# A change to a kernel

A Trainium2 kernel in raw Bass. Each change is traced through the code before it is run; then its result is given, and at the end why.

## The inputs

From the reference program:

~~~python
kernel_name = 'mk_perceiver_d2_seqx_r4_4034c3'
~~~

The reference program's inputs, by name, type and shape:

~~~text
x: float32 [2, 64, 1024]
ctx_4096: float32 [2, 1024, 1024]
L0_xattn_W_lin1: float32 [128, 512]
L0_xattn_b_lin1: float32 [128]
L0_xattn_W_lin2: float32 [128, 512]
L0_xattn_b_lin2: float32 [128]
L0_xattn_W_conv1: float32 [64, 128]
L0_xattn_W_conv2: float32 [128, 128]
L0_xattn_W_conv3: float32 [64, 256]
L0_attn_wq: float32 [1024, 1024]
L0_attn_wk: float32 [1024, 1024]
L0_attn_wv: float32 [1024, 1024]
L0_attn_wo: float32 [1024, 1024]
L0_ffn_W_base: float32 [1024, 1024]
L0_ffn_b_base: float32 [1024]
L0_ffn_W_gate: float32 [8, 1024]
L0_ffn_W_thr: float32 [1024]
L0_ffn_b_thr: float32 [1]
L0_ffn_A_w: float32 [8, 16, 1024]
L0_ffn_B_w: float32 [8, 1024, 16]
L1_xattn_Wq: float32 [1024, 4096]
L1_xattn_Wk: float32 [1024, 512]
L1_xattn_Wv: float32 [1024, 512]
L1_xattn_Wo: float32 [4096, 1024]
L1_attn_wq: float32 [4096, 1024]
L1_attn_wk: float32 [1024, 1024]
L1_attn_wv: float32 [1024, 1024]
L1_attn_wo: float32 [1024, 4096]
L1_ffn_router_weight: float32 [64, 1024]
L1_ffn_router_bias: float32 [64]
L1_ffn_expert_bias: float32 [64, 1024]
~~~

## The kernel

This version passes the check below. Parts that the changes do not touch are left out, as marked.

~~~python
from contextlib import ExitStack
import concourse.bass as bass
from concourse import mybir
F32 = mybir.dt.float32
F16 = mybir.dt.float16
I32 = mybir.dt.int32
U32 = mybir.dt.uint32
ALU = mybir.AluOpType
ACT = mybir.ActivationFunctionType
AX = mybir.AxisListType
P = 128
B, C, N = 2, 64, 1024
NBLK = N // P
METHODS = 4
KW = 10
GP = 12
GROWS = GP * KW
BP = 2 * GP
BCOLS = BP * KW
BODIES = -(-N // BP)
TAIL_NEW = N - (BODIES - 1) * BP
RUNS = 2 * B
OUTC = (64, 128)
# ... lines 24 to 27 left out
CHUNK = 4096
SLOTS = 3
ARENA = 18960
# ... lines 31 to 38 left out
AGROUPS = 4
# ... lines 40 to 42 left out
def build(nc, a, out, stop=None):
    ctx = ExitStack()
    with ctx:
        def sb(name, shape, dt):
            return ctx.enter_context(nc.sbuf_tensor(name, shape, dt))
        def sem(name):
            return ctx.enter_context(nc.semaphore(name))
# ... lines 50 to 52 left out
        ident = sb("ident", [P, P], F32)
        identh = sb("identh", [P, P], F16)
        ring = sb("ring", [P, SLOTS, CHUNK], F32)
        keysT = sb("keysT", [P, 4, B * KV], F32)
        vals = sb("vals", [P, B * NBLK, 512], F32)
        small = sb("small", [P, 64], F32)
        bstat = sb("bstat", [P, BODIES, 6], F32)
        arena = sb("arena", [P, ARENA], F32)
        used = [0]
        def take(n, dt=F32):
            lo = used[0]
            used[0] += n
            assert used[0] <= ARENA, used[0]
            return arena[:, lo:lo + n]
        FSW = N + 12
# ... lines 68 to 79 left out
        fs = take(2 * FSW).rearrange("p (t n) -> p t n", t=2)
        fc_off = used[0]
        fc = take(2 * N).rearrange("p (t n) -> p t n", t=2)
        fsr_off = used[0]
        fsr = take(NBLK * METHODS * C).rearrange("p (k c) -> p k c", c=C)
        fn = take(NBLK * P).rearrange("p (k c) -> p k c", k=NBLK)
        f0 = take(N)
        hc_off = used[0]
# ... lines 88 to 100 stand in the diff
        def place(n, *dims):
            lo = spot[0]
            spot[0] += n
            assert spot[0] <= ARENA, spot[0]
            return arena[:, lo:lo + n]
# ... lines 106 to 161 left out
        wconv3 = sb("wconv3", [P, 2, 64], F32)
        wp = [sb(f"wp{l}", [P, 2, OUTC[l]], F32) for l in range(2)]
        wc = [sb(f"wc{l}", [P, 2, OUTC[l]], F32) for l in range(2)]
# ... lines 165 to 167 left out
        ps_s = ctx.enter_context(nc.psum_tensor("ps_s", [P, 2, 2, 512], F32))
        ps_pt = ctx.enter_context(nc.psum_tensor("ps_pt", [P, 2, 512], F32))
        ps_o = ctx.enter_context(nc.psum_tensor("ps_o", [P, 512], F32))
# ... lines 171 to 173 left out
        ps_h, ps_f = ps_s[:, 1, 0], ps_s[:, 1, 1]
        y_ps = (ps_vh[:], ps_f)
        x_bank = (ps_o, ps_vh)
        proj_bank = (ps_o[:], ps_h)
        keys_d = dram("keys_d", (64, P))
        feat_d = [dram(f"feat_d{l}", (P, N)) for l in range(2)]
# ... lines 180 to 195 stand in the diff
                     "ctx2": arena[:, fs_off:fs_off + CHUNK], "ctx3": ring[:, 2, :]}
        FIRST = ["xk", "ctx0", "xv", "ctx1", "ctx2", "ctx3"]
        stream_row = {nm: i for i, nm in enumerate(["xk", "xv", "ctx0", "ctx1", "ctx2", "ctx3"]
                                                   + [n for n in WEIGHTS if n not in ("xk", "xv")])}
        loads = {nm: (i % SLOTS, 16 * (i // SLOTS + 1)) for i, nm in enumerate(WEIGHTS)}
# ... lines 201 to 212 left out
        def run_of(layer, b):
            return 2 * layer + b
        @block.sync
        def _(sp):
            sp.dma_start(coord, a["coords"]).then_inc(S["coord_in"], 16)
            sp.dma_start(x[:], a["x"]).then_inc(S["x_in"], 16)
            for dst, src in ((ident[:], "ident"), (identh[:], "identh"), (lower[:], "lower"),
# ... lines 220 to 222 left out
                sp.dma_start(dst, a[src]).then_inc(S["const_in"], 16)
            def stream(lo, hi):
                for i in range(lo, hi):
                    if i >= SLOTS:
                        sp.wait_ge(*used_at(WEIGHTS[i - SLOTS]))
                    else:
                        sp.wait_ge(S["ctx_ps"], 32)
                    sp.dma_start(ring[:, i % SLOTS, :], a["wstream"][stream_row[WEIGHTS[i]]]).then_inc(slot_in[i % SLOTS], 16)
            def sorted_in(r):
# ... lines 232 to 249 stand in the diff
                        sp.dma_start(fc[64 * h:64 * h + 64, t, :],
# ... lines 251 to 260 stand in the diff
                sp.dma_start(ctx_place[nm], a["wstream"][stream_row[nm]]).then_inc(S[nm + "_in"], 16)
# ... lines 262 to 274 stand in the diff
                sp.wait_ge(S["out_done"], 16)
                return
            sp.wait_ge(S["x1_ready"], 1)
            for dst, src in ((cosn, a["cosn"]), (sinn, a["sinn"]), (causal, a["causal"]), (wgate, a["wgate"]),
                             (lora_b, a["lora_b"]), (bbase, a["bbase"].partition_broadcast(P)),
                             (bthr, a["bthr"].partition_broadcast(P))):
                sp.dma_start(dst, src).then_inc(S["late_in"], 16)
            stream(SLOTS, WEIGHTS.index("sq0") + 3)
            sp.wait_ge(S["x_ready"], 3)
            for dst, src in ((samebatch, a["samebatch"]), (wroute, a["wroute"]), (ebias[0:64, :], a["ebias"]),
                             (rbias, a["rbias"].partition_broadcast(P))):
                sp.dma_start(dst, src).then_inc(S["late2_in"], 16)
            stream(WEIGHTS.index("sq0") + 3, len(WEIGHTS))
            n = {"x2": 1, "x3": 2, "x4": 3, "x5": 4}.get(stop, 5)
            sp.wait_ge(S["x_ready"], n)
            sp.dma_start(out, x[:]).then_inc(S["out_done"], 16)
            sp.wait_ge(S["out_done"], 16)
        CONSTS = 16 * 12
        LATE, LATE2 = 16 * 7, 16 * 4
        def scatter(pool, r, j):
            layer, b = divmod(r, B)
            m, k = divmod(j, NBLK)
            if j == 0 and layer == 0:
                pool.wait_ge(S["rank_ready"], b + 1)
                pool.wait_ge(S["fnT_ev"], 2)
            elif j == 0:
                pool.wait_ge(S["fnT_ev"], 3 + b)
            col = (m * B + b) * NBLK + k
            pool.indirect_dma_start(
                out=sorted_d[r], out_offset=bass.IndirectOffsetOnAxis(ap=rowidx[:, col:col + 1], axis=0),
                in_=fn[:, k, 64 * b:64 * b + 64], in_offset=None).then_inc(scattered[r], 16)
# ... lines 306 to 311 left out
        def xt_body(pool, base, t, par):
            u = base + t
            par = par if not isinstance(t, int) else u % 2
            if not isinstance(t, int) or u >= 2:
                pool.wait_ge(S["v_done"], u - 1)
            dst = xt[:, par, :, :].rearrange("p t (n k) -> p t n k", k=KW)
            if isinstance(t, int) and t == 0:
                nc.gpsimd.tensor_tensor(dst[:, :, 0:5, :], fh, centre(0, 5), ALU.subtract)
                nc.gpsimd.tensor_tensor(dst[:, :, 5:BP, :], win(t, 5, BP - 5), centre(5, BP - 5), ALU.subtract)\
                    .then_inc(S["xt_ready"], 1)
            else:
                n0 = n0_of(t)
                nc.gpsimd.tensor_tensor(dst, win(t, n0, BP), centre(n0, BP), ALU.subtract).then_inc(S["xt_ready"], 1)
        def norm_half(pool, base, t, par, g):
            u = base + t
            par = par if not isinstance(t, int) else u % 2
            if True:
                pool.wait_ge(S["recip_ready"], 2 * u + g + 1)
                pr = p_sb[0:GROWS, par].rearrange("p (f g k) n -> p f g k n", f=2, g=2)[:, :, g]
                sums = rsum[0:GROWS, par, 1].rearrange("p (f g k) -> p f g k", f=2, g=2)[:, :, g]
# ... lines 332 to 334 left out
        def _(pool):
# ... lines 336 to 338 left out
            def powers(n, rows=P):
                pool.wait_ge(S["pow_ready"], n)
                nc.gpsimd.tensor_tensor(small[0:rows, 2:3], small[0:rows, 1:2], small[0:rows, 8:9], ALU.pow)\
                    .then_inc(S["pow_done"], 1)
            powers(1)
            pool.wait_ge(S["ln_ready"], 1)
            pool.dma_start(feat_d[0], f0).then_inc(S["feat_out0"], 16)
# ... lines 346 to 354 left out
            for r in range(RUNS):
                layer, b = divmod(r, B)
                pool.wait_ge(S["fsT_ev"], 4 * (r + 1))
                pool.wait_ge(S["fh_ready"], r + 1)
                pool.wait_ge(S["fc_in"], 64 * (r + 1))
# ... lines 360 to 367 stand in the diff
                    if not isinstance(t, int) or t + 3 < BODIES:
                        xt_body(pool, base, t + 3, 1 - par)
                    if not isinstance(t, int) or t + 1 < BODIES:
                        norm_half(pool, base, t + 1, 1 - par, 0)
                if r + 1 < RUNS:
# ... lines 373 to 376 left out
                else:
                    step(0, p0)
                    with pool.Fori(1, BODIES - 4, 2) as t:
                        step(t, p1)
# ... lines 381 to 390 stand in the diff
            def normalise(n):
                pool.wait_ge(S["g_recip"], n + 1)
                pr = (gp if n < AGROUPS else sp_)[:, n % 2]
                nc.gpsimd.tensor_tensor(pr, pr, gsum[:, n % 2, 3, :].unsqueeze(2).broadcast_to([P, 4, P]), ALU.mult)\
# ... lines 395 to 404 left out
        def ctx_chunk(pe, c):
# ... lines 406 to 411 left out
            for j in range(8):
                g = 8 * c + j
                if g >= 2:
                    pe.wait_ge(S["ctx_ev"], g - 1)
# ... lines 416 to 418 left out
                    pe.wait_ge(S["xv_in"], 16)
                for k in range(KT):
                    if j < 4:
                        mm = nc.tensor.matmul(bank, wk[:, k, q * P:(q + 1) * P], cx[:, k, :], start=k == 0, stop=k == KT - 1)
# ... lines 423 to 442 stand in the diff
            pe.wait_ge(S["ln_ready"], 1)
            for h in range(2):
                if h:
                    pe.wait_ge(S["fnT_ev"], h)
                for k in range(4):
                    mm = nc.tensor.transpose(ps_f[:, k * P:(k + 1) * P], f0[:, (4 * h + k) * P:(4 * h + k + 1) * P], ident[:])
                mm.then_inc(S["fnT_ps"], 1)
            ctx_chunk(pe, 0)
            pe.wait_ge(S["key_ready"], 1)
            pe.wait_ge(S["fnT_ev"], 2)
            nc.tensor.transpose(ps_f[0:64, 0:P], key[:].bitcast(F32), ident[:]).then_inc(S["keyT_ps"], 1)
            for c in range(1, 4):
                ctx_chunk(pe, c)
            for l in range(2):
                O = OUTC[l]
                bank = ps_s[:, 0, l]
                for t in range(2):
                    nc.tensor.matmul(bank[:, t * P:t * P + O], wlin_n[:, l, t * P:(t + 1) * P], wconv[l][:], start=True, stop=True)
                bank = (ps_pt[:, 0], ps_pt[:, 1])[l]
                for t in range(2):
                    nc.tensor.matmul(bank[:, t * P:t * P + O], wlin_c[:, l, t * P:(t + 1) * P], wconv[l][:], start=True, stop=True)
                mm = nc.tensor.matmul(bank[0:O, 256:257], wconv[l][:], blin[:, l:l + 1], start=True, stop=True)
# ... lines 465 to 484 stand in the diff
                    pe.wait_ge(S["xt_ready"], u + 1)
                    if not st or u >= 2:
                        pe.wait_ge(S["exp_done"], 2 * u - 2)
                    for half in range(2):
                        q = slice(64 * half, 64 * half + 64)
# ... lines 490 to 498 left out
                def values(t, par):
                    u = base + t
                    st = isinstance(t, int)
                    pe.wait_ge(S["xt_ready"], u + 1)
                    if not st or u >= 1:
                        pe.wait_ge(S["v_ev"], u)
                    if not st or t >= 3:
                        pe.wait_ge(S["h_read"], u - 2)
                    elif r:
                        pe.wait_ge(S["h_read"], base)
                    for g in range(2):
                        for k in range(2):
                            mm = nc.tensor.transpose(ps_v[0:GROWS, g, k * P:(k + 1) * P],
                                                     xt[:, par, k, g * GROWS:(g + 1) * GROWS], identh[:])
                    mm.then_inc(S["v_done"], 1)
# ... lines 514 to 521 stand in the diff
                    for h in range(4):
                        mm = nc.tensor.transpose(ps_pt[0:GROWS, g, h * GROWS:(h + 1) * GROWS],
                                                 p_sb[0:GROWS, par, 4 * (h % 2) + 2 * g + h // 2, :],
                                                 ident[0:GROWS, 0:GROWS])
                    mm.then_inc(S["t_done"], 1)
                def attend(t, par):
                    u = base + t
                    st = isinstance(t, int)
                    pe.wait_ge(S["v_ev"], u + 1)
                    if not st or u >= 1:
                        pe.wait_ge(S["o_ev"], u)
                    for g in range(2):
                        pe.wait_ge(S["pt_ev"], 2 * u + g + 1)
# ... lines 535 to 540 left out
                def project(t, par):
                    u = base + t
                    st = isinstance(t, int)
                    pe.wait_ge(S["o_ev"], u + 1)
                    pe.wait_ge(S["v_ev"], base + BODIES if st and t >= BODIES - 2 else u + 3)
                    if not st or u >= 1:
                        pe.wait_ge(S["h_read"], u)
                    for k in range(2):
# ... lines 549 to 567 stand in the diff
                step(0, p0)
                step(1, p1)
                step(2, p0)
                with pe.Fori(3, BODIES - 2, 2) as t:
                    step(t, p1)
                    step(t + 1, p0)
# ... lines 574 to 593 stand in the diff
                pe.wait_ge(S["hn_ready"], n + 1)
                for h in range(2):
                    for k in range(4):
                        mm = nc.tensor.transpose(ps_pt[:, h, k * P:(k + 1) * P], hn[:, (4 * h + k) * P:(4 * h + k + 1) * P], ident[:])
# ... lines 598 to 794 left out
            nc.tensor.transpose(ps_pt[0:64, 0, 0:P], route[:, 4, :], ident[:]).then_inc(S["routeT_ps"], 1)
# ... lines 796 to 800 left out
        def _(act):
            for h in range(2):
                act.wait_ge(S["fnT_ps"], h + 1)
                nc.scalar.copy(fn[:, 4 * h:4 * h + 4, :], ps_f.rearrange("p (k c) -> p k c", k=4)).then_inc(S["fnT_ev"], 1)
            for g in range(32):
                c, j = divmod(g, 8)
                if g == 8:
                    act.wait_ge(S["keyT_ps"], 1)
                    nc.scalar.copy(keycol[:], ps_f[0:64, 0:P]).then_inc(S["keycol_ready"], 1)
                act.wait_ge(S["ctx_ps"], g + 1)
                bank = (ps_o[:], ps_h)[g % 2]
                if j < 4:
                    lo = (c // 2) * KV + (c % 2) * 512
                    dst = keysT[:, j, lo:lo + 512]
                else:
                    dst = vals[:, 4 * c + j - 4, :]
                nc.scalar.copy(dst, bank).then_inc(S["ctx_ev"], 1)
            act.wait_ge(S["wp_ps"], 1)
            for l in range(2):
                O = OUTC[l]
                for t in range(2):
                    nc.scalar.copy(wp[l][:, t, :], ps_s[:, 0, l, t * P:t * P + O])
# ... lines 823 to 851 stand in the diff
                    st = isinstance(t, int)
                    act.wait_ge(S["v_done"], u + 1)
                    if not st or u >= 2:
                        act.wait_ge(S["pv_done"], u - 1)
                    nc.scalar.copy(vs_sb[0:GROWS, par, :, :], ps_v[0:GROWS, :, 0:256]).then_inc(S["v_ev"], 1)
                def exponentials(t, par, g):
                    u = base + t
                    st = isinstance(t, int)
# ... lines 860 to 867 left out
                    e.then_inc(S["exp_done"], 1)
                def outputs_out(t, par):
                    u = base + t
                    st = isinstance(t, int)
                    act.wait_ge(S["pv_done"], u + 1)
                    if not st or u >= 2:
                        act.wait_ge(S["w_done"], u - 1)
                    nc.scalar.copy(o_sb[:, par, :, :], ps_o[:, 0:2 * BCOLS].rearrange("p (t n) -> p t n", t=2))\
                        .then_inc(S["o_ev"], 1)
                p0 = base % 2
# ... lines 878 to 889 stand in the diff
                step(0, p0)
                step(1, p1)
                step(2, p0)
# ... lines 893 to 898 stand in the diff
            if stop == "x1":
                return
            def tokens_out(n):
                for h in range(2):
                    act.wait_ge(S["hT_ps"], 2 * n + h + 1)
                    nc.scalar.copy(hT[:, 4 * h:4 * h + 4, :], heads(ps_pt[:, h], P)).then_inc(S["hT_ev"], 1)
            def proj_out(nm, dst, rows=P):
# ... lines 906 to 908 left out
                src = proj_bank[g % 2][0:rows, 0:w]
                if len(dst.shape) == 4:
                    src = src.rearrange("p (h b n) -> p h b n", h=dst.shape[1], b=dst.shape[2])
                nc.scalar.copy(dst, src).then_inc(S["proj_ev"], 1)
            def turn_out(nm, dst):
                n = TURNS.index(nm)
                act.wait_ge(S["turn_ps"], n + 1)
                src = ps_pt[:, n % 2]
                src = src.rearrange("p (h b n) -> p h b n", h=4, b=B) if len(dst.shape) == 4 else heads(src, P)
                nc.scalar.copy(dst, src).then_inc(S["turn_ev"], 1)
# ... lines 919 to 925 left out
            def group_turn_out(n):
# ... lines 927 to 929 left out
                nc.scalar.copy((gpT if n < AGROUPS else spT)[:, n % 2], heads(ps_pt[:, n % 2], P)).then_inc(S["g_tev"], 1)
            def group_out(n):
                act.wait_ge(S["g_pv"], n + 1)
                if n < AGROUPS:
                    q = slice(64 * (n % 2), 64 * (n % 2) + 64)
                    dst = aoT[q, 4 * (n // 2):4 * (n // 2) + 4, :]
                    src = heads(proj_bank[n % 2][q, :], P)
                else:
                    dst = soT[:, 4 * (n - AGROUPS):4 * (n - AGROUPS) + 4, :]
                    src = heads(proj_bank[n % 2], P)
                nc.scalar.copy(dst, src).then_inc(S["g_oev"], 1)
# ... lines 941 to 961 left out
            nc.scalar.copy(loraT, ps_pt[:, 0, 0:P]).then_inc(S["gateT_ev"], 1)
# ... lines 963 to 981 left out
            def x_turn_out(n):
                for j in range(3):
# ... lines 984 to 987 left out
                    if j < 2:
                        nc.scalar.copy(xpT[:, n % 2, 4 * j:4 * j + 4, :], heads(ps_pt[:, m % 2], P)).then_inc(S["t_tev"], 1)
                    else:
                        nc.scalar.copy(xpT[0:64, n % 2, 8, :], ps_pt[0:64, m % 2, 0:P]).then_inc(S["t_tev"], 1)
            def x_out(n):
# ... lines 993 to 995 left out
                nc.scalar.copy(soT[:, h0:h0 + 2, 64 * b:64 * b + 64], heads(x_bank[n % 2][:, 0:P], 64)).then_inc(S["t_oev"], 1)
            def tail_out(c):
                act.wait_ge(S["tail_ps"], c + 1)
                nc.scalar.copy(xtail[:, 8 * c:8 * c + 8, :], heads(x_bank[c % 2][:], 64)).then_inc(S["tail_ev"], 1)
# ... lines 1000 to 1027 left out
            nc.scalar.copy(rT[0:64, :], ps_pt[0:64, 0, 0:P]).then_inc(S["routeT_ev"], 1)
        @block.vector
        def _(dve):
            chain = [0]
            def link(ins):
                chain[0] += 1
                ins.then_inc(S["vchain"], 1)
# ... lines 1035 to 1045 stand in the diff
            link(V.memset(expo[:], 0x20000000))
            dve.wait_ge(S["coord_in"], 16)
            cv = coord.rearrange("p i (b k) -> p (i b) k", b=B)
            link(V.tensor_reduce(ext[:, 0, :], cv, AX.X, ALU.max))
            V.tensor_reduce(ext[:, 1, :], cv, AX.X, ALU.min, negate=True).then_inc(S["minmax_ready"], 1)
# ... lines 1051 to 1054 left out
            V.tensor_scalar(f0, x[:], small[:, 0:1], small[:, 2:3], ALU.subtract, ALU.mult).then_inc(S["ln_ready"], 1)
# ... lines 1056 to 1121 left out
            for b in range(B):
# ... lines 1123 to 1135 left out
                V.tensor_copy(small[:, 24:25], small[:, 8:9]).then_inc(S["keyrow_free"], 1)
                dve.wait_ge(S["keyrow_free"], b + 1)
                bc = [cnt[:, i, :].rearrange("p (m b k) -> p b m k", m=METHODS, b=B)[:, b] for i in range(3)]
                rk = ranks[:].rearrange("p (m b k) -> p b m k", m=METHODS, b=B)[:, b]
                ro = rankoff[:].rearrange("p (m b k) -> p b m k", m=METHODS, b=B)[:, b]
                ri = rowidx[:].rearrange("p (m b k) -> p b m k", m=METHODS, b=B)[:, b]
                link(V.tensor_tensor(rk, bc[0], bc[1], ALU.add))
# ... lines 1143 to 1166 stand in the diff
                    dve.wait_ge(S["s_done"], u + 1)
                    if not st or u >= 2:
                        dve.wait_ge(S["exp_done"], 2 * u - 2)
                    V.tensor_reduce(negmax[0:GROWS, par, 0, :],
                                    ps_s[0:GROWS, par, :, 0:4 * GROWS].rearrange("p g (h n) -> p g h n", h=4),
# ... lines 1172 to 1175 left out
                def sums(t, par, g):
                    u = base + t
                    st = isinstance(t, int)
                    if not st or u >= 2:
                        dve.wait_ge(S["norm_done"], 2 * u - 3 + g)
                    dve.wait_ge(S["exp_done"], 2 * u + g + 1)
                    i, o = (rsum[0:GROWS, par, w].rearrange("p (f g k) -> p f g k", f=2, g=2)[:, :, g] for w in range(2))
                    V.reciprocal(o, i).then_inc(S["recip_ready"], 1)
                def probs_out(t, par, g):
                    u = base + t
                    st = isinstance(t, int)
# ... lines 1187 to 1189 left out
                    V.tensor_copy(pt_sb[0:GROWS, par, 4 * g:4 * g + 4, :],
                                  ps_pt[0:GROWS, g, 0:4 * GROWS].rearrange("p (h n) -> p h n", h=4)).then_inc(S["pt_ev"], 1)
                def add_centre(t, par):
# ... lines 1193 to 1195 left out
                    if isinstance(t, int) and t == 0:
                        dve.wait_ge(S["hc_ready"], 2 * r + 2)
                    hcw = bass.AP(tensor=arena, offset=hc_off + n0, ap=[[ARENA, O], [1, BP], [0, KW]])
                    hv = hs[0:O, par, :].rearrange("p (n k) -> p n k", k=KW)
                    V.tensor_tensor(hv, ps_hg[0:O, :].rearrange("p (n k) -> p n k", k=KW), hcw, ALU.add)\
                        .then_inc(S["h_read"], 1)
                def statistics(t, par):
# ... lines 1203 to 1205 left out
                    dve.wait_ge(S["h_read"], u + 1)
# ... lines 1207 to 1210 left out
                    last = V.tensor_reduce(bass.AP(tensor=arena, offset=mx_off + n0, ap=[[ARENA, O], [1, BP]]), hv,
                                           AX.X, ALU.max)
                    if tail:
                        last.then_inc(S["stats_ready"], 1)
# ... lines 1215 to 1233 stand in the diff
                step(1, p1)
                step(2, p0)
                with dve.Fori(3, BODIES - 2, 2) as t:
                    step(t, p1)
# ... lines 1238 to 1266 stand in the diff
            norm_stats(P, bstat[:, 0:2, :])
            link(V.tensor_scalar(mx, f0, small[:, 0:1], small[:, 2:3], ALU.subtract, ALU.mult))
            link(V.scalar_tensor_tensor(mx, mx, 0.2, mx, ALU.mult, ALU.max))
            V.tensor_tensor(x[:], x[:], mx, ALU.add).then_inc(S["x1_ready"], 1)
            if stop == "x1":
                return
            def layer_norm(n):
                dve.wait_ge(S["x1_ready"] if n == 0 else S["x_ready"], max(n, 1))
# ... lines 1275 to 1279 left out
                V.tensor_scalar(hn, x[:], small[:, 0:1], small[:, 2:3], ALU.subtract, ALU.mult).then_inc(S["hn_ready"], 1)
            def group_max(n, mask, scale):
# ... lines 1282 to 1291 left out
                V.tensor_scalar(gsum[:, k, 1, :], gsum[:, k, 0, :], -scale, None, ALU.mult).then_inc(S["g_negmax"], 1)
# ... lines 1293 to 1301 left out
            def residual(n):
                dve.wait_ge(S["y_ps"], n)
                V.tensor_tensor(x[:, 0:512], x[:, 0:512], y_ps[0], ALU.add)
                V.tensor_tensor(x[:, 512:N], x[:, 512:N], y_ps[1], ALU.add).then_inc(S["x_ready"], 1)
            layer_norm(0)
            dve.wait_ge(S["late_in"], LATE)
            for i, v in enumerate((aq, ak)):
# ... lines 1309 to 1312 left out
                for e in range(2):
                    last = V.tensor_tensor(r4[:, :, :, e], v4[:, :, :, 1 - e], s4[:, :, e].unsqueeze(1).broadcast_to([P, 16, 32]), ALU.mult)
# ... lines 1315 to 1339 left out
            V.tensor_tensor(heads(lora, 16), heads(gates[:, 0:128], 16), tiny[:, 24:32].unsqueeze(2).broadcast_to([P, 8, 16]),
                            ALU.mult).then_inc(S["gate_ready"], 1)
# ... lines 1342 to 1390 left out
            for h in range(2):
                c = slice(512 * h, 512 * h + 512)
                last = V.scalar_tensor_tensor(hn[:, c], hn[:, c], tiny[:, 16:17], y_ps[h], ALU.mult, ALU.add)
            link(last)
            V.tensor_tensor(x[:], x[:], hn, ALU.add).then_inc(S["x_ready"], 1)
# ... lines 1396 to 1467 left out
~~~

## The check

Each version is built for the chip and then run in the instruction-level simulator with its race detector on. The run must end, and the outputs must be finite and agree with the reference within bounds. A version can fail by a data race, a semaphore race, a deadlock, NaN or inf, wrong values, a read of memory that it has not written, or a refusal by the build. The simulator fills memory that was never written with NaN and refuses most reads of bytes that still belong to an earlier tile.

## Change 1, to the kernel above

~~~diff
--- before.py
+++ after.py
@@ -88,13 +88,14 @@
         hc = take(N)
         mx_off = used[0]
         mx = take(N)
-        fsp = arena[:, hc_off:hc_off + 2 * N].rearrange("p (k n) -> p k n", k=NBLK)
-        c16 = take(256).bitcast(F16)
-        c32 = take(512)
+        fsp = ring[:, 2, 0:2 * N].rearrange("p (k n) -> p k n", k=NBLK)
+        c16 = ring[:, 2, 2 * N:3 * N].bitcast(F16)
+        c32 = ring[:, 1, 2 * N:4 * N]
         fh = take(2 * 5 * KW).rearrange("p (t n k) -> p t n k", t=2, n=5)
         junk = take(N).bitcast(F16).rearrange("p (k n) -> p k n", k=2)
-        f2 = fsr.rearrange("p k c -> p (k c)")[:, 0:N]
-        g01 = fsr.rearrange("p k c -> p (k c)")[:, N:2 * N]
+        flat = fsr.rearrange("p k c -> p (k c)")
+        f2 = (ring[:, 1, 0:N], flat[:, 0:N])
+        g01 = (ring[:, 1, N:2 * N], flat[:, N:2 * N])
         def scratch(lo, n, dt=F32):
             return arena[:, o_off + lo:o_off + lo + n].bitcast(dt)
         spot = [0]
@@ -180,16 +181,17 @@
         sorted_d = [dram(f"sorted_d{r}", (METHODS * N, C)) for r in range(RUNS)]
         names = ("xk_in xv_in ctx0_in ctx1_in ctx2_in ctx3_in x_in coord_in const_in vchain minmax_ready minmax_all pow_ready pow_done ln_ready feat_out0 "
                  "keyT_ps keycol_ready keys_out keyrow_in keyrow_free rank_ready fnT_ps fnT_ev "
-                 "fsr_in fsT_ps fsT_ev fc_in fh_ready wp_ps wp_ev c16_ready hc_ps hc_ready "
+                 "fsr_in fsT_ps fsT_ev fc_in fh_ready wp_ps wp_ev c16_ready c32_ready hc_ps hc_ready "
                  "counted key_ready fsp_ready stats_ready h3_out ctx_ps ctx_ev "
                  "xt_ready s_done v_done t_done pv_done w_done rowmax negmax_ready exp_done recip_ready norm_done "
-                 "v_ev pt_ev o_ev h_read feat_ready feat_out g01_in h3_ps x1_ready x_ready out_done "
+                 "v_ev pt_ev o_ev h_read feat_ready feat_out h3_ps x1_ready x_ready out_done "
                  "late_in late2_in hn_ready hT_ps hT_ev w_used proj_ps proj_ev rope_ready turn_ps turn_ev "
                  "g_s g_masked g_max g_negmax g_exp g_recip g_norm g_t g_tev g_pv g_oev tail_ps tail_ev tail_max "
                  "t_s t_max t_exp t_norm t_t t_tev t_pv t_oev y_ps gate_max gate_exp gate_ready gateT_ps gateT_ev "
                  "route_max route_exp route_ready routeT_ps routeT_ev dchain").split()
         S = {n: sem(n) for n in names}
         scattered = [sem(f"scattered{r}") for r in range(RUNS)]
+        g01_in = [sem(f"g01_in{b}") for b in range(B)]
         slot_in = [sem(f"slot_in{i}") for i in range(SLOTS)]
         ctx_place = {"xk": ring[:, 0, :], "ctx0": ring[:, 2, :], "xv": ring[:, 1, :],
                      "ctx1": vals[:, NBLK:2 * NBLK, :].rearrange("p k n -> p (k n)"),
@@ -232,18 +234,16 @@
                 sp.wait_ge(scattered[r], 16 * METHODS * NBLK)
                 if r:
                     sp.wait_ge(S["fsp_ready"], r)
-                if r == RUNS - 1:
-                    sp.wait_ge(S["h3_ps"], 1)
                 sp.dma_start(fsr, sorted_d[r].rearrange("(k q) c -> q k c", q=P)).then_inc(S["fsr_in"], 16)
             def centres_in(r):
                 layer, b = divmod(r, B)
                 if layer == 0:
                     sp.wait_ge(S["feat_out0"], 16)
                 else:
-                    sp.wait_ge(S["feat_out"], 32)
+                    sp.wait_ge(S["feat_out"], 16 * (b + 1))
                 if r:
                     sp.wait_ge(S["xt_ready"], BODIES * r)
-                    sp.wait_ge(S["c16_ready"], 4 * r)
+                    sp.wait_ge(S["c16_ready"], r)
                 for t in range(2):
                     for h in range(2):
                         src = feat_d[layer]
@@ -251,10 +251,11 @@
                                      bass.AP(tensor=src.tensor, offset=(64 * b + 32 * t + 16 * h) * N,
                                              ap=[[0, METHODS], [N, 16], [1, N]])).then_inc(S["fc_in"], 16)
             def earlier_in(b):
-                sp.wait_ge(S["fsp_ready"], run_of(1, b) + 1)
-                sp.wait_ge(S["feat_out"], 32)
+                sp.wait_ge(S["feat_out"], 16 * (b + 1))
+                if b:
+                    sp.wait_ge(S["fsp_ready"], RUNS)
                 for l in range(2):
-                    sp.dma_start(g01[64 * l:64 * l + 64, :], feat_d[l][64 * b:64 * b + 64, :]).then_inc(S["g01_in"], 16)
+                    sp.dma_start(g01[b][64 * l:64 * l + 64, :], feat_d[l][64 * b:64 * b + 64, :]).then_inc(g01_in[b], 16)
             for nm in FIRST:
                 if nm == "ctx3":
                     sp.wait_ge(S["ctx_ps"], 8)
@@ -262,13 +263,20 @@
             sp.wait_ge(S["ctx_ps"], 24)
             centres_in(0)
             sorted_in(0)
-            stream(0, SLOTS)
+            stream(0, 1)
             for r in range(1, RUNS):
-                if r == RUNS - 1:
-                    earlier_in(0)
                 sorted_in(r)
                 centres_in(r)
+                if r - 1 < B:
+                    sp.wait_ge(S["feat_ready"], r)
+                    sp.dma_start(feat_d[1][64 * (r - 1):64 * r, :], f0[0:64, :]).then_inc(S["feat_out"], 16)
+            earlier_in(0)
             earlier_in(1)
+            sp.wait_ge(S["fsT_ps"], 4 * RUNS)
+            sp.wait_ge(S["c32_ready"], RUNS)
+            stream(2, 3)
+            sp.wait_ge(S["h3_ps"], B)
+            stream(1, 2)
             if stop == "x1":
                 sp.wait_ge(S["x1_ready"], 1)
                 sp.dma_start(out, x[:]).then_inc(S["out_done"], 16)
@@ -360,8 +368,11 @@
                 base = BODIES * r
                 p0 = base % 2
                 p1 = 1 - p0
-                for t in range(3):
-                    xt_body(pool, base, t, (base + t) % 2)
+                xt_body(pool, base, 0, p0)
+                if r:
+                    powers(1 + r, OUTC[(r - 1) // B])
+                xt_body(pool, base, 1, p1)
+                xt_body(pool, base, 2, p0)
                 norm_half(pool, base, 0, p0, 0)
                 def step(t, par):
                     norm_half(pool, base, t, par, 1)
@@ -381,10 +392,7 @@
                         step(t + 1, p0)
                     for t in range(BODIES - 4, BODIES):
                         step(t, (base + t) % 2)
-                powers(2 + r, OUTC[layer])
-                if layer == 0:
-                    pool.wait_ge(S["feat_ready"], r + 1)
-                    pool.dma_start(feat_d[1][64 * b:64 * b + 64, :], f0[0:64, :]).then_inc(S["feat_out"], 16)
+            powers(1 + RUNS, OUTC[1])
             powers(2 + RUNS)
             if stop == "x1":
                 return
@@ -423,20 +431,16 @@
                     else:
                         mm = nc.tensor.matmul(bank, cx[:, k, q * P:(q + 1) * P], wv[:, k, :], start=k == 0, stop=k == KT - 1)
                 mm.then_inc(S["ctx_ps"], 1)
-        def front_transposes(pe, r):
+        def sorted_transposes(pe, r, t):
             pe.wait_ge(S["fsp_ready"], r + 1)
+            par = (BODIES * r + t) % 2
             if r:
-                pe.wait_ge(S["exp_done"], 2 * BODIES * r)
-                pe.wait_ge(S["fnT_ev"], min(2 + r, 4))
-            for t in range(2):
-                for h in range(2):
-                    n = 4 * r + 2 * t + h
-                    if n:
-                        pe.wait_ge(S["fsT_ev"], n)
-                    for k in range(4):
-                        src = fsp[:, 4 * h + k, 128 * t:128 * t + 128]
-                        mm = nc.tensor.transpose(ps_f[:, k * P:(k + 1) * P], src, ident[:])
-                    mm.then_inc(S["fsT_ps"], 1)
+                pe.wait_ge(S["exp_done"], 2 * (BODIES * r - 1 + t))
+            for h in range(2):
+                for k in range(4):
+                    src = fsp[:, 4 * h + k, 128 * t:128 * t + 128]
+                    mm = nc.tensor.transpose(ps_s[:, par, h, k * P:(k + 1) * P], src, ident[:])
+                mm.then_inc(S["fsT_ps"], 1)
         @block.tensor
         def _(pe):
             pe.wait_ge(S["const_in"], CONSTS)
@@ -465,20 +469,21 @@
             mm.then_inc(S["wp_ps"], 1)
             pe.wait_ge(S["wp_ev"], 1)
             pe.wait_ge(S["keycol_ready"], 1)
+            pe.wait_ge(S["ctx_ev"], 32)
+            for t in range(2):
+                sorted_transposes(pe, 0, t)
             for r in range(RUNS):
                 layer, b = divmod(r, B)
                 O = OUTC[layer]
                 base = BODIES * r
-                front_transposes(pe, r)
-                pe.wait_ge(S["fsT_ev"], 4 * (r + 1))
-                for h in range(2):
+                def centre_output(h):
+                    pe.wait_ge(S["c32_ready"], r + 1)
+                    if r:
+                        pe.wait_ge(S["pt_ev"], 2 * base)
                     for t in range(2):
-                        n = 4 * r + 2 * h + t
-                        pe.wait_ge(S["c16_ready"], n + 1)
-                        if t == 0:
-                            pe.wait_ge(S["hc_ready"], 2 * r + h)
-                        mm = nc.tensor.matmul(ps_f[0:O, :], wc[layer][:, t, :], c32, start=t == 0, stop=t == 1)
-                        mm.then_inc(S["hc_ps"], 1)
+                        mm = nc.tensor.matmul(ps_pt[0:O, h, :], wc[layer][:, t, :], c32[:, N * t + 512 * h:N * t + 512 * h + 512],
+                                              start=t == 0, stop=t == 1)
+                    mm.then_inc(S["hc_ps"], 1)
                 def scores(t, par):
                     u = base + t
                     st = isinstance(t, int)
@@ -514,8 +519,8 @@
                 def turn_probs(t, par, g):
                     u = base + t
                     st = isinstance(t, int)
-                    if st and t == 0 and r == RUNS - 1:
-                        pe.wait_ge(S["h3_out"], 1)
+                    if st and t == 0:
+                        pe.wait_ge(S["hc_ready"], 2 * r + g + 1)
                     if not st or u >= 1:
                         pe.wait_ge(S["pt_ev"], 2 * u + g - 1)
                     pe.wait_ge(S["norm_done"], 2 * u + g + 1)
@@ -549,19 +554,33 @@
                         mm = nc.tensor.matmul(ps_hg[0:O, :], wp[layer][:, k, :], o_sb[:, par, k, :],
                                               start=k == 0, stop=k == 1)
                     mm.then_inc(S["w_done"], 1)
+                def batch_features(b):
+                    pe.wait_ge(S["feat_ready"], b + 1)
+                    pe.wait_ge(S["o_ev"], base)
+                    for k in range(NBLK):
+                        mm = nc.tensor.transpose(ps_o[:, k * 64:(k + 1) * 64], f0[0:64, k * P:(k + 1) * P], ident[0:64, 0:64])
+                    mm.then_inc(S["fnT_ps"], 1)
+                    pe.wait_ge(S["fnT_ev"], 3 + b)
                 p0 = base % 2
                 p1 = 1 - p0
-                pe.wait_ge(S["hc_ready"], 2 * r + 2)
                 scores(0, p0)
                 values(0, p0)
+                centre_output(0)
                 scores(1, p1)
+                centre_output(1)
                 def step(t, par, last=False):
                     turn_probs(t, par, 0)
                     if not isinstance(t, int) or t + 2 < BODIES:
                         scores(t + 2, par)
+                    if last and r + 1 < RUNS:
+                        sorted_transposes(pe, r + 1, 0)
                     if not last:
                         values(t + 1, 1 - par)
                     turn_probs(t, par, 1)
+                    if last and r + 1 < RUNS:
+                        sorted_transposes(pe, r + 1, 1)
+                    if isinstance(t, int) and t == 0 and 0 < r <= B:
+                        batch_features(r - 1)
                     if not isinstance(t, int) or t:
                         project(t - 1, 1 - par)
                     attend(t, par)
@@ -574,20 +593,15 @@
                 step(BODIES - 2, p1)
                 step(BODIES - 1, p0, last=True)
                 project(BODIES - 1, p0)
-                if layer == 0:
-                    pe.wait_ge(S["feat_ready"], r + 1)
-                    pe.wait_ge(S["exp_done"], 2 * (base + BODIES))
-                    for k in range(NBLK):
-                        mm = nc.tensor.transpose(ps_f[:, k * 64:(k + 1) * 64], f0[0:64, k * P:(k + 1) * P], ident[0:64, 0:64])
-                    mm.then_inc(S["fnT_ps"], 1)
-                else:
-                    pe.wait_ge(S["feat_ready"], r + 1)
-                    pe.wait_ge(S["g01_in"], 32 * (b + 1))
-                    for h in range(2):
-                        cols = slice(512 * h, 512 * h + 512)
-                        nc.tensor.matmul(ps_pt[64 * b:64 * b + 64, h, :], wconv3[:, 0, :], g01[:, cols], start=True, stop=False)
-                        mm = nc.tensor.matmul(ps_pt[64 * b:64 * b + 64, h, :], wconv3[:, 1, :], f2[:, cols], start=False, stop=True)
-                    mm.then_inc(S["h3_ps"], 1)
+            for b in range(B):
+                pe.wait_ge(S["feat_ready"], B + b + 1)
+                pe.wait_ge(g01_in[b], 32)
+                pe.wait_ge(S["pt_ev"], 2 * BODIES * RUNS)
+                for h in range(2):
+                    cols = slice(512 * h, 512 * h + 512)
+                    nc.tensor.matmul(ps_pt[64 * b:64 * b + 64, h, :], wconv3[:, 0, :], g01[b][:, cols], start=True, stop=False)
+                    mm = nc.tensor.matmul(ps_pt[64 * b:64 * b + 64, h, :], wconv3[:, 1, :], f2[b][:, cols], start=False, stop=True)
+                mm.then_inc(S["h3_ps"], 1)
             if stop == "x1":
                 return
             def transpose_tokens(n):
@@ -823,29 +837,33 @@
                     nc.scalar.copy(wc[l][:, t, :], ps_pt[:, l, t * P:t * P + O])
                 cp = nc.scalar.copy(cb[0:O, l:l + 1], ps_pt[0:O, l, 256:257])
             cp.then_inc(S["wp_ev"], 1)
+            def regroup(r):
+                act.wait_ge(S["fsr_in"], 16 * (r + 1))
+                if r:
+                    act.wait_ge(S["fsT_ps"], 4 * r)
+                for m in range(METHODS):
+                    cp = nc.scalar.copy(fsp.rearrange("p k (h m c) -> p m k h c", h=4, m=METHODS)[:, m],
+                                        fsr.rearrange("p (m k) (h c) -> p m k h c", m=METHODS, h=4)[:, m])
+                cp.then_inc(S["fsp_ready"], 1)
+            def sorted_out(r, t):
+                par = (BODIES * r + t) % 2
+                if r:
+                    act.wait_ge(S["xt_ready"], BODIES * r)
+                for h in range(2):
+                    act.wait_ge(S["fsT_ps"], 4 * r + 2 * t + h + 1)
+                    nc.scalar.copy(fs[:, t, 5 + 512 * h:5 + 512 * h + 512], ps_s[:, par, h]).then_inc(S["fsT_ev"], 1)
+            regroup(0)
+            sorted_out(0, 0)
+            sorted_out(0, 1)
             for r in range(RUNS):
                 layer, b = divmod(r, B)
                 O = OUTC[layer]
                 base = BODIES * r
-                act.wait_ge(S["fsr_in"], 16 * (r + 1))
-                if r:
-                    act.wait_ge(S["feat_ready"], r)
-                for m in range(METHODS):
-                    cp = nc.scalar.copy(fsp.rearrange("p k (h m c) -> p m k h c", h=4, m=METHODS)[:, m],
-                                        fsr.rearrange("p (m k) (h c) -> p m k h c", m=METHODS, h=4)[:, m])
-                cp.then_inc(S["fsp_ready"], 1)
-                for t in range(2):
-                    for h in range(2):
-                        n = 4 * r + 2 * t + h
-                        act.wait_ge(S["fsT_ps"], n + 1)
-                        if r and n == 4 * r:
-                            act.wait_ge(S["xt_ready"], base)
-                        nc.scalar.copy(fs[:, t, 5 + 512 * h:5 + 512 * h + 512], ps_f).then_inc(S["fsT_ev"], 1)
-                for h in range(2):
-                    act.wait_ge(S["hc_ps"], 4 * r + 2 * h + 2)
-                    if r and h == 0:
+                def centre_out(h):
+                    act.wait_ge(S["hc_ps"], 2 * r + h + 1)
+                    if r:
                         act.wait_ge(S["h_read"], base)
-                    nc.scalar.activation(hc[0:O, 512 * h:512 * h + 512], ps_f[0:O, :], ACT.Identity,
+                    nc.scalar.activation(hc[0:O, 512 * h:512 * h + 512], ps_pt[0:O, h], ACT.Identity,
                                          bias=cb[0:O, layer:layer + 1]).then_inc(S["hc_ready"], 1)
                 def values_out(t, par):
                     u = base + t
@@ -878,12 +896,18 @@
                 p1 = 1 - p0
                 values_out(0, p0)
                 exponentials(0, p0, 0)
+                centre_out(0)
                 exponentials(0, p0, 1)
+                centre_out(1)
                 def step(t, par, last=False):
+                    if last and r + 1 < RUNS:
+                        sorted_out(r + 1, 0)
                     if not last:
                         exponentials(t + 1, 1 - par, 0)
                     if not isinstance(t, int) or t:
                         outputs_out(t - 1, 1 - par)
+                    if last and r + 1 < RUNS:
+                        sorted_out(r + 1, 1)
                     if not last:
                         values_out(t + 1, 1 - par)
                         exponentials(t + 1, 1 - par, 1)
@@ -893,6 +917,8 @@
                 with act.Fori(3, BODIES - 2, 2) as t:
                     step(t, p1)
                     step(t + 1, p0)
+                if r + 1 < RUNS:
+                    regroup(r + 1)
                 step(BODIES - 2, p1)
                 step(BODIES - 1, p0, last=True)
                 outputs_out(BODIES - 1, p0)
@@ -1035,11 +1061,15 @@
                 dve.wait_ge(S["vchain"], chain[0])
             V = nc.vector
             pows = [0]
-            def norm_stats(rows, stats):
+            def begin_stats(rows, stats):
                 pows[0] += 1
                 link(V.bn_aggr(small[0:rows, 0:2], stats))
                 V.tensor_scalar(small[0:rows, 1:2], small[0:rows, 1:2], EPS, None, ALU.add).then_inc(S["pow_ready"], 1)
+            def end_stats():
                 dve.wait_ge(S["pow_done"], pows[0])
+            def norm_stats(rows, stats):
+                begin_stats(rows, stats)
+                end_stats()
             V.memset(small[:, 8:9], -0.5)
             V.memset(small[:, 9:10], 0.0)
             V.memset(cnt[:], 0.0)
@@ -1143,24 +1173,41 @@
                 link(V.tensor_tensor(rk, rk, bc[2], ALU.add))
                 link(V.tensor_tensor(rk, rk, ro, ALU.add))
                 V.tensor_copy(ri, rk).then_inc(S["rank_ready"], 1)
-            for r in range(RUNS):
-                layer, b = divmod(r, B)
-                O = OUTC[layer]
-                base = BODIES * r
-                for h in range(2):
-                    for t in range(2):
-                        n = 4 * r + 2 * h + t
-                        dve.wait_ge(S["fc_in"], 64 * (r + 1))
-                        if n:
-                            dve.wait_ge(S["hc_ps"], n)
-                        link(V.tensor_copy(c16, fc[:, t, 512 * h:512 * h + 512]))
-                        V.tensor_copy(c32, c16).then_inc(S["c16_ready"], 1)
+            def centres(r):
+                dve.wait_ge(S["fc_in"], 64 * (r + 1))
+                dve.wait_ge(S["hc_ps"] if r else S["ctx_ps"], 2 * r if r else 32)
+                V.tensor_copy(c16, fc.rearrange("p t n -> p (t n)")).then_inc(S["c16_ready"], 1)
+                dve.wait_ge(S["c16_ready"], r + 1)
+                V.tensor_copy(c32, c16).then_inc(S["c32_ready"], 1)
+            def first_windows(r):
                 dve.wait_ge(S["fsT_ev"], 4 * (r + 1))
                 for n in range(5):
                     V.tensor_copy(fh[:, :, n, 0:n + 6], fs[:, :, 5:n + 11])
                     if n < 4:
                         V.tensor_copy(fh[:, :, n, n + 6:KW], fs[:, :, n + 10:n + 11].broadcast_to([P, 2, 4 - n]))
                 V.tensor_copy(fs[:, :, N + 5:N + 9], fs[:, :, N + 4:N + 5].broadcast_to([P, 2, 4])).then_inc(S["fh_ready"], 1)
+            def run_statistics(r):
+                dve.wait_ge(S["stats_ready"], r + 1)
+                begin_stats(OUTC[r // B], bstat[0:OUTC[r // B], :, :])
+            def run_output(r):
+                layer, b = divmod(r, B)
+                O = OUTC[layer]
+                end_stats()
+                link(V.tensor_scalar(mx[0:O, :], mx[0:O, :], small[0:O, 0:1], small[0:O, 2:3], ALU.subtract, ALU.mult))
+                if layer == 0:
+                    dve.wait_ge(S["fnT_ps"], 2 + b)
+                    dve.wait_ge(S["feat_out"] if b else S["feat_out0"], 16)
+                    dst = f0[0:64, :]
+                else:
+                    dve.wait_ge(S["fsp_ready"], RUNS if b else 1)
+                    dst = f2[b]
+                V.scalar_tensor_tensor(dst, mx[0:O, :], 0.2, mx[0:O, :], ALU.mult, ALU.max).then_inc(S["feat_ready"], 1)
+            centres(0)
+            first_windows(0)
+            for r in range(RUNS):
+                layer, b = divmod(r, B)
+                O = OUTC[layer]
+                base = BODIES * r
                 def row_max(t, par):
                     u = base + t
                     st = isinstance(t, int)
@@ -1215,19 +1262,28 @@
                 p0 = base % 2
                 p1 = 1 - p0
                 row_max(0, p0)
+                if r:
+                    run_output(r - 1)
                 row_max(1, p1)
                 sums(0, p0, 0)
+                sums(0, p0, 1)
                 def step(t, par, last=False):
                     st = isinstance(t, int)
-                    sums(t, par, 1)
                     if not last:
                         sums(t + 1, 1 - par, 0)
                     probs_out(t, par, 0)
                     if not st or t + 2 < BODIES:
                         row_max(t + 2, par)
                     probs_out(t, par, 1)
+                    if st and t == 0 and 0 < r <= B:
+                        dve.wait_ge(S["fnT_ps"], 2 + r)
+                        dve.wait_ge(scattered[r - 1], 16 * METHODS * NBLK)
+                        q = slice(64 * (r - 1), 64 * r)
+                        V.tensor_copy(fn[:, :, q], ps_o[:].rearrange("p (k c) -> p k c", k=NBLK)).then_inc(S["fnT_ev"], 1)
                     if not st or t >= 1:
                         add_centre(t - 1, 1 - par)
+                    if not last:
+                        sums(t + 1, 1 - par, 1)
                     if not st or t >= 1:
                         statistics(t - 1, 1 - par)
                 step(0, p0)
@@ -1238,29 +1294,18 @@
                     step(t + 1, p0)
                 step(BODIES - 2, p1)
                 step(BODIES - 1, p0, last=True)
+                if r + 1 < RUNS:
+                    centres(r + 1)
+                    first_windows(r + 1)
                 add_centre(BODIES - 1, p0)
                 statistics(BODIES - 1, p0)
-                dve.wait_ge(S["stats_ready"], r + 1)
-                norm_stats(O, bstat[0:O, :, :])
-                link(V.tensor_scalar(mx[0:O, :], mx[0:O, :], small[0:O, 0:1], small[0:O, 2:3], ALU.subtract, ALU.mult))
-                if layer == 0:
-                    if b:
-                        dve.wait_ge(S["feat_out"], 16)
-                    dve.wait_ge(S["fnT_ps"], 2 + b)
-                    dve.wait_ge(S["feat_out0"], 16)
-                    V.scalar_tensor_tensor(f0[0:64, :], mx[0:64, :], 0.2, mx[0:64, :], ALU.mult, ALU.max).then_inc(S["feat_ready"], 1)
-                    dve.wait_ge(S["fnT_ps"], 3 + b)
-                    dve.wait_ge(scattered[b], 16 * METHODS * NBLK)
-                    V.tensor_copy(fn[:, :, 64 * b:64 * b + 64], ps_f.rearrange("p (k c) -> p k c", k=NBLK)).then_inc(S["fnT_ev"], 1)
-                else:
-                    if b:
-                        dve.wait_ge(S["h3_ps"], b)
-                    dve.wait_ge(S["fsp_ready"], r + 1)
-                    V.scalar_tensor_tensor(f2, mx, 0.2, mx, ALU.mult, ALU.max).then_inc(S["feat_ready"], 1)
-                    dve.wait_ge(S["h3_ps"], b + 1)
-                    dve.wait_ge(S["feat_out"], 32)
-                    q = slice(64 * b, 64 * b + 64)
-                    V.tensor_copy(f0[q, :], ps_pt[q].rearrange("p h n -> p (h n)")).then_inc(S["h3_out"], 1)
+                run_statistics(r)
+            run_output(RUNS - 1)
+            for b in range(B):
+                dve.wait_ge(S["h3_ps"], b + 1)
+                dve.wait_ge(S["feat_out"], 32)
+                q = slice(64 * b, 64 * b + 64)
+                V.tensor_copy(f0[q, :], ps_pt[q].rearrange("p h n -> p (h n)")).then_inc(S["h3_out"], 1)
             dve.wait_ge(S["h3_out"], 2)
             for h in range(2):
                 link(V.bn_stats(bstat[:, h, :], f0[:, 512 * h:512 * h + 512]))
~~~

### Trace

1. Hunks in order.
 - Placement: `fsp` and `c16` go to ring slot 2, `c32` to ring slot 1 `[2N:4N]`. `f2`/`g01` become pairs, in ring slot 1 `[0:2N]` and in `fsr`.
 - Names: `c32_ready` is new, and `g01_in` becomes one semaphore per batch.
 - sync: thresholds change. The `feat_d[1]` store moves here from Pool. `stream` is split into slots 0, 2, 1.
 - Pool: `powers` moves after `xt_body(0)` of the next run.
 - PE: sorted transposes go to `ps_s`, centre output to `ps_pt`, features to `ps_o`, and h3 comes after all runs.
 - ACT: `regroup`, `sorted_out` and `centre_out` are moved.
 - DVE: stats are split in two, `centres`/`first_windows` come early, `sums(.,1)` comes earlier, and h3 copies come at the end.

2. Ring slots. Slot 2 held ctx3 and slot 1 held xv. Can `regroup(0)` overwrite ctx3 while PE reads it? ACT has already passed `act.wait_ge(S["ctx_ps"], g + 1)` with g=31, so all 32 groups are complete. `centres(0)` waits ctx_ps 32 before writing `c16` and `c32`. Extents: `fsp` is [0,2048), `c16` is [2048,3072) floats (2048 halves), `c32` is [2048,4096) of slot 1, and `f2[0]`/`g01[0]` are [0,2048). Nothing overlaps, and F16 to F32 copies in SBUF are plain.

3. Slot release. `stream(2,3)` waits fsT_ps 16 and c32_ready 4. Each `sorted_transposes` gives 2, so a run gives 4 and the total is 16; the last `c16` read is c32_ready 4. `stream(1,2)` waits h3_ps 2, which PE raises after the hc matmuls that read `c32` and after the reads of `f2[0]` and `g01[0]`. The Trainium skill's tensor-engine page states that matmuls start and end in program order. Slot 0 waits ctx_ps 32. Closed.

4. BODIES = ceil(1024/24) = 43. sync trips:
 - r=1: scattered[1], fsp_ready 1, then xt_ready 43 and c16_ready 1, then feat_ready 1, then the store.
 - r=2: scattered[2], fsp_ready 2, feat_out 16, xt_ready 86, c16_ready 2, feat_ready 2, store.
 - r=3: scattered[3], fsp_ready 3, feat_out 32, xt_ready 129.

 feat_ready 1 comes from `run_output(0)` inside DVE run 1. It needs `centres(1)`, whose fc load was issued before that wait, so no cycle. Can both stores be in flight on `feat_out`? `run_output(1)` waits feat_out 16 before feat_ready 2, so the second store starts after the first has landed.

5. Powers. The LN is pow 1. Run 1 uses `powers(2, OUTC[0])`, run 2 `powers(3, OUTC[0])`, run 3 `powers(4, OUTC[1])`, then 5 and 6. DVE has called `begin_stats` 1+r times when `run_output(r-1)` executes, and `pows[0]` matches. Pool waits pow_ready after `xt_body(0)`. The matching stats need w_done of body 42, and nothing later on Pool. `mx` is overwritten by `statistics(0)` in step 1, after `run_output` on DVE, and the `h_read` wait there falls behind `feat_ready` in the same queue.

6. Sorted transposes across a run boundary, r=0 to 1: the parity for t=0 is 43%2=1. Body 41 used parity 1, and the wait is exp_done 2*(43-1)=84, which is bodies 0..41. t=1 has parity 0, body 42, exp_done 86. Right banks. Could `scores(0)` of run 1 overwrite `ps_s` before ACT copies it? It waits xt_ready 44, and Pool's `xt_body(0)` waits fsT_ev 8. Closed. Run 0: PE waits wp_ev, keycol_ready and ctx_ev 32 before writing the four banks.

7. Cycle at the last step? PE order: turn_probs(42,0), transposes t=0, turn_probs(42,1), transposes t=1, project(41). ACT: sorted_out 0, outputs_out(41), sorted_out 1. `project(41)` needs outputs_out(41), which needs only transposes t=0 and attend(41). No cycle. `sorted_out` needs xt_ready 43, and Pool issues xt 42 at step 39. DVE's `centres(1)` and `first_windows(1)` need these, and PE's `project(42)` waits on neither.

8. `regroup(r+1)` sits before ACT step 41 and needs all 32 scatters of run r+1. With ACT held there, exponentials through body 41 are finished, so Pool can pass step 40. The lines placing the scatters are left out; 32 scatters over 43 steps leave room, but the placement is not visible.

9. Centre output, r=1: c32_ready 2, pt_ev 86, then banks `ps_pt[:,0]` and `ps_pt[:,1]`. hc_ps is 2 per run; ACT waits 3 and 4; `centres(2)` waits 4. ACT also waits h_read 43 before `hc` is rewritten. `turn_probs(0,g)` waits hc_ready 2r+g+1, so the bank is read before reuse. ACT and PE are on different banks at any moment. `centre_out(0)` before `exponentials(0,1)` needs `values(0)` and `centre_output(0)` on PE, both free.

10. `batch_features(0)` in run 1 step 0: feat_ready 1, o_ev 43, eight 64-column transposes filling 512 columns of `ps_o`, fnT_ps 3, wait fnT_ev 3. DVE's copy follows `probs_out(0,1)`, whose t_done comes from the turn before `batch_features`. `attend(0)` follows the fnT_ev wait. DVE waits scattered[0] before changing batch 0 columns of `fn`. Pool's scatter for run 2 waits fnT_ev 3; `norm_half(0,1)` is first in Pool's step 0, so DVE can reach the copy. Run 2 gives 4 likewise. f0: `run_output(1)` waits fnT_ps 3 and feat_out 16.

11. `sums` order: (0,0),(0,1),(1,0),(1,1) keeps recip_ready 2u+g+1. At step t, `sums(t+1,1)` waits norm_done 2u, both halves of body t-1, and exp_done 2(u+1)+2. ACT needs pv_done of body t-1 and v_done of t+1, both issued by PE without that sum. Closed.

12. h3 inputs. `f2[1]` is written after fsp_ready 4, as is `g01[1]`, so `fsr` has been read by then. `f2[0]` waits fsp_ready 1, behind ctx_ps 32 on ACT. PE waits feat_ready 3 and 4, and `g01_in[b]` 32, which is two DMAs of 16 each.

13. h3 banks. PE for b=1 waits feat_ready 4 and does not wait for h3_out 1. DVE may read `ps_pt[0:64]` while PE writes `ps_pt[64:128]` in the same banks. Is this a collision? The Trainium skill's PSUM page measures the same bank in different 32-partition quadrants as clean, and the zero region covers only the written quadrants. Bytes are disjoint: partitions 0-63 are quadrants 0 and 1, 64-127 are 2 and 3. It holds unless the detector works by whole bank. Both writes wait pt_ev 344, all probability reads.

14. Final f0 writes wait feat_out 32; the DVE already saw fnT_ps 4. The h3 stats wait h3_out 2. Closed.

15. No certain fault was found. The riskiest new access is step 13's shared bank, closed by the quadrant rule, followed by the `regroup` position of step 8, whose scatter placement is unseen. The riskiest overwrite, `ps_s` by `scores(0)`, is closed by Pool's fsT_ev wait. The forecast is a pass.

Verdict before the run: it passes the check (chance of passing: 77 in 100).

### Result

The version passed the check.

## Why change 1 passed

A near version failed with a semaphore race:

~~~text
SemaphoreRace: PE (I-3541) waits for semaphore $159 g01_in >= 32, which can be met by SP (I-118) (incremented it to 16), SP (I-119) (incremented it to 32) and also by SP (I-122) (incremented it to 48), SP (I-123) (incremented it to 64): on hardware the wait may pass after either.
~~~

From that version to this one:

~~~diff
--- before.py
+++ after.py
@@ -185,5 +185,5 @@
                  "counted key_ready fsp_ready stats_ready h3_out ctx_ps ctx_ev "
                  "xt_ready s_done v_done t_done pv_done w_done rowmax negmax_ready exp_done recip_ready norm_done "
-                 "v_ev pt_ev o_ev h_read feat_ready feat_out g01_in h3_ps x1_ready x_ready out_done "
+                 "v_ev pt_ev o_ev h_read feat_ready feat_out h3_ps x1_ready x_ready out_done "
                  "late_in late2_in hn_ready hT_ps hT_ev w_used proj_ps proj_ev rope_ready turn_ps turn_ev "
                  "g_s g_masked g_max g_negmax g_exp g_recip g_norm g_t g_tev g_pv g_oev tail_ps tail_ev tail_max "
@@ -192,4 +192,5 @@
         S = {n: sem(n) for n in names}
         scattered = [sem(f"scattered{r}") for r in range(RUNS)]
+        g01_in = [sem(f"g01_in{b}") for b in range(B)]
         slot_in = [sem(f"slot_in{i}") for i in range(SLOTS)]
         ctx_place = {"xk": ring[:, 0, :], "ctx0": ring[:, 2, :], "xv": ring[:, 1, :],
@@ -255,5 +256,5 @@
                     sp.wait_ge(S["fsp_ready"], RUNS)
                 for l in range(2):
-                    sp.dma_start(g01[b][64 * l:64 * l + 64, :], feat_d[l][64 * b:64 * b + 64, :]).then_inc(S["g01_in"], 16)
+                    sp.dma_start(g01[b][64 * l:64 * l + 64, :], feat_d[l][64 * b:64 * b + 64, :]).then_inc(g01_in[b], 16)
             for nm in FIRST:
                 if nm == "ctx3":
@@ -595,5 +596,5 @@
             for b in range(B):
                 pe.wait_ge(S["feat_ready"], B + b + 1)
-                pe.wait_ge(S["g01_in"], 32 * (b + 1))
+                pe.wait_ge(g01_in[b], 32)
                 pe.wait_ge(S["pt_ev"], 2 * BODIES * RUNS)
                 for h in range(2):
@@ -1266,7 +1267,7 @@
                 row_max(1, p1)
                 sums(0, p0, 0)
+                sums(0, p0, 1)
                 def step(t, par, last=False):
                     st = isinstance(t, int)
-                    sums(t, par, 1)
                     if not last:
                         sums(t + 1, 1 - par, 0)
@@ -1282,4 +1283,6 @@
                     if not st or t >= 1:
                         add_centre(t - 1, 1 - par)
+                    if not last:
+                        sums(t + 1, 1 - par, 1)
                     if not st or t >= 1:
                         statistics(t - 1, 1 - par)
~~~

The easiest place to break is the count on the earlier-feature loads. SP issues `earlier_in(0)` and `earlier_in(1)` one after the other. The second waits only on `feat_out` and `fsp_ready`, never on PE's consumption of the first. All four loads can therefore be in flight before PE reaches its batch 0 wait.

In the near version they shared `S["g01_in"]`, and PE waited `32 * (b + 1)`. The message names that wait: `g01_in >= 32` could be met by SP I-118 and I-119 (16, 32) or also by I-122 and I-123 (48, 64). The last two are likely the batch 1 loads.

The passing version increments `g01_in[b]` and waits `pe.wait_ge(g01_in[b], 32)`. Each semaphore gets exactly two increments of 16, so 32 is its final value and only that batch's loads can reach it.

The deciding rule is in the message. The Trainium skill's DMA page supports it for hardware: two DMAs in flight on one semaphore can fill each other's count before the first has landed.

`feat_out` is still shared by two stores, but `run_output(1)` waits for 16 before `feat_ready` reaches 2, and SP waits for that before the second store.

The trace in hindsight. The forecast was right. Step 12 recorded the deciding fact, `g01_in[b]` at 32 from two loads of 16, but did not say why a shared count would fail. Step 4 did ask that question, and closed it, for `feat_out`.

Step 15 named the shared `ps_pt` banks of step 13 as riskiest. The run settles that the checker accepts them; for the chip the argument rests on the quadrant measurements of the PSUM page. Step 8 rested on left-out scatter lines, and the pass settles only that this placement does not hang in the simulator. Step 11's new `sums` order recounts correctly.

To carry over. When loads for several batches are issued ahead of their consumer, check that every later load's increment is ordered after the consumer's wait for the earlier one, or after the increments that this wait counts. Otherwise give each batch its own semaphore, as here, or wait for the total of all the loads, as with `const_in`.
